# A change to a kernel

A Trainium2 kernel in raw Bass. Each change is traced through the code before it is run; then its result is given, and at the end why.

## The inputs

From the reference program:

~~~python
kernel_name = 'mk_vit_tower_cls_d1_tok_img1024_r4_01a92c'
~~~

The reference program's inputs, by name, type and shape:

~~~text
x: float32 [16, 96, 96, 3]
cls_tok: float32 [1, 1, 256]
L0_tok_W_proj: float32 [256, 768]
L0_tok_b_proj: float32 [256]
L0_tok_pos_emb: float32 [36, 256]
L0_attn_Wq: float32 [256, 256]
L0_attn_Wk: float32 [256, 256]
L0_attn_Wv: float32 [256, 256]
L0_attn_Wo: float32 [256, 256]
L0_attn_bo: float32 [256]
L0_attn_betas: float32 [1, 4, 1, 1]
L0_attn_mem: float32 [4, 64, 64]
L0_attn_z: float32 [4, 64, 1]
L0_ffn_ln_gamma: float32 [256]
L0_ffn_ln_beta: float32 [256]
L0_ffn_router_w: float32 [8, 256]
L0_ffn_w12: float32 [8, 2048, 256]
L0_ffn_w3: float32 [8, 256, 1024]
~~~

## The kernel

This version passes the check below. Parts that the changes do not touch are left out, as marked.

~~~python
from contextlib import ExitStack
import numpy as np
import concourse.bass as bass
from concourse import mybir
F32 = mybir.dt.float32
F32R = mybir.dt.float32r
BF16 = mybir.dt.bfloat16
U32 = mybir.dt.uint32
ALU = mybir.AluOpType
ACT = mybir.ActivationFunctionType
AX_X = mybir.AxisListType.X
P = 128
D = 256
KD = D // P
IMAGES, SIDE, PATCH, CHANNELS = 16, 96, 16, 3
NPATCH = (SIDE // PATCH) ** 2
S = NPATCH + 1
T = IMAGES * S
KE = PATCH * PATCH * CHANNELS // P
IMG_PER_GROUP = P // S
G_ROWS = IMG_PER_GROUP * S
GROUPS = -(-T // G_ROWS)
ROWS = [min(G_ROWS, T - g * G_ROWS) for g in range(GROUPS)]
HEADS, HD = 4, 64
HALF = T // 2
EXPERTS, TOPK = 8, 2
F = 1024
FC = F // P
CAP = -(-T * TOPK * 5 // (4 * EXPERTS))
CW = 192
TAIL = CW - P
PAIRS = EXPERTS // 2
EPS = 1e-5
W12_PARTS = 4
W12_PART = KD * 2 * F // W12_PARTS
FAR = 4096.0
MASKED = -3.0e38
def vit_tower(nc, xT, wpT, pos_cls, bias_rows, wqkvoT, bo, betas, mem_diag, z4, gamma, beta, routerT, w12T, w3T,
              c_mask, c_before, c_ident, c_slots, c_token, c_dup, c_head, out):
    with ExitStack() as ctx:
        def sb(name, shape, dt=F32):
            return ctx.enter_context(nc.sbuf_tensor(name, shape, dt))
# ... lines 43 to 54 stand in the diff
        top = sb("top", [G_ROWS, GROUPS, 8])
        top_i = sb("top_i", [G_ROWS, GROUPS, 8], U32)
        top_f = sb("top_f", [G_ROWS, GROUPS, 8])
        hot0 = sb("hot0", [G_ROWS, GROUPS, EXPERTS])
        hot1 = sb("hot1", [G_ROWS, GROUPS, EXPERTS])
        hot = sb("hot", [G_ROWS, GROUPS, EXPERTS])
        place = sb("place", [G_ROWS, EXPERTS, GROUPS])
        gap = sb("gap", [G_ROWS, GROUPS])
        e1 = sb("e1", [G_ROWS, GROUPS])
        p0 = sb("p0", [G_ROWS, GROUPS])
        p1 = sb("p1", [G_ROWS, GROUPS])
        wt = sb("wt", [G_ROWS, EXPERTS, GROUPS])
        wt1 = sb("wt1", [G_ROWS, EXPERTS, GROUPS])
        info = sb("info", [G_ROWS, EXPERTS, GROUPS, 4], F32R)
        w12 = [sb(f"w12_{b}", [P, KD * 2 * F]) for b in range(2)]
        w3 = [sb(f"w3_{b}", [P, FC * D]) for b in range(2)]
        def split_buffers(b):
            return [sb(f"{n}_{b}", [P, size], F32R) for n, size in
                    (("w12_hi", KD * 2 * F), ("w12_lo", KD * 2 * F), ("w3_hi", FC * D), ("w3_lo", FC * D))]
        w_split = [split_buffers(0)]
# ... lines 75 to 80 stand in the diff
        mask_bf = sb1("mask_bf", [G_ROWS, G_ROWS], BF16)
        mask = sb1("mask", [G_ROWS, G_ROWS])
        before = sb1("before", [G_ROWS, G_ROWS])
        ones = sb1("ones", [G_ROWS, G_ROWS])
        x_flat = sb1("x_flat", [P, GROUPS * KE * G_ROWS])
# ... lines 86 to 91 left out
        wp_sb = sb1("wp_sb", [P, KE, D])
        w_sb = sb1("w_sb", [P, 4, KD, D])
        bo_b = sb1("bo_b", [G_ROWS, D])
        gamma_b = sb1("gamma_b", [G_ROWS, D])
        beta_b = sb1("beta_b", [G_ROWS, D])
        router_sb = sb1("router_sb", [P, KD, EXPERTS])
# ... lines 98 to 103 left out
        h = sb1("h", [G_ROWS, GROUPS, D])
        hn = sb1("hn", [G_ROWS, GROUPS, D])
        hnT = sb1("hnT", [P, KD, T])
        v_sb = sb1("v_sb", [G_ROWS, GROUPS, D])
        qT = sb1("qT", [P, 2, T])
        kT = sb1("kT", [P, 2, T])
        qneg = sb1("qneg", [P, 2, T])
        sqT = sb1("sqT", [P, 2, T])
# ... lines 112 to 114 left out
        denT = sb1("denT", [2 * HEADS, T], F32R)
# ... lines 116 to 123 left out
        xnT = sb1("xnT", [P, 2, KD, G_ROWS])
# ... lines 125 to 129 left out
        rstd1 = sb1("rstd1", [G_ROWS, GROUPS])
        rstd2 = sb1("rstd2", [G_ROWS, GROUPS])
        minus_half = sb1("minus_half", [G_ROWS, 1])
        dense.close()
# ... lines 134 to 148 stand in the diff
        in_pos = sem("in_pos")
        pos_done = sem("pos_done")
        in_attn = sem("in_attn")
        in_ffn = sem("in_ffn")
# ... lines 153 to 189 left out
        h2_stored = sem("h2_stored")
# ... lines 191 to 208 left out
        pick_done = sem("pick_done")
        gather_done = sem("gather_done")
        xb_done = sem("xb_done")
        slots_in_psum = sem("slots_in_psum")
# ... lines 213 to 218 stand in the diff
        w3_hi_done = sem("w3_hi_done")
# ... lines 220 to 226 stand in the diff
        scattered = [sem(f"scattered{n}") for n in range(4)]
        def cols(g):
            return slice(g * G_ROWS, g * G_ROWS + ROWS[g])
        WIDE = [(m, n) for m in range(2) for n in range(2)]
        def half(n):
            return slice(n * HALF, (n + 1) * HALF)
        S_BANK = ((0, 1), (2, 3))
        PT_BANK = 4
        PV_BANK, WO_BANK = 5, 6
        ROUTER_BANK = 7
        PLACE_BANK = 3
        block = ctx.enter_context(nc.Block())
# ... lines 239 to 245 stand in the diff
            sp.sem_inc(hid_lo_done, 4)
            for g in range(GROUPS):
                sp.dma_start(x_sb[:, g, :, :], xT[g]).then_inc(in_x[g], 16)
                if g == 0:
                    sp.dma_start(pos[:, :], pos_cls).then_inc(in_pos, 16)
                    sp.dma_start(bias[:, :], bias_rows).then_inc(in_pos, 16)
            sp.dma_start(mask[:, :], c_mask).then_inc(in_attn, 16)
            sp.dma_start(bo_b[:, :], bo.partition_broadcast(G_ROWS)).then_inc(in_attn, 16)
            sp.dma_start(gate[:, :], betas.partition_broadcast(G_ROWS)).then_inc(in_attn, 16)
            sp.dma_start(z_sb[:, :, :], z4).then_inc(in_attn, 16)
            sp.dma_start(mem_bd[:, :, :], mem_diag).then_inc(in_attn, 16)
            sp.dma_start(head_rows[:, :, :], c_head).then_inc(in_attn, 16)
            for b in range(2):
                sp.dma_start(w12[b][:, :], w12T[b]).then_inc(w12_in[b], 16)
                sp.dma_start(w3[b][:, :], w3T[b]).then_inc(w3_in[b], 16)
                if b == 0:
                    sp.dma_start(gamma_b[:, :], gamma.partition_broadcast(G_ROWS)).then_inc(in_ffn, 16)
                    sp.dma_start(beta_b[:, :], beta.partition_broadcast(G_ROWS)).then_inc(in_ffn, 16)
                    sp.dma_start(router_sb[:, :, :], routerT).then_inc(in_ffn, 16)
                    sp.dma_start(before[:, :], c_before).then_inc(in_ffn, 16)
                    sp.dma_start(slot_iota[:, :], c_slots.partition_broadcast(G_ROWS)).then_inc(in_ffn, 16)
                    sp.dma_start(expert_iota[:, :], c_slots[0:EXPERTS].partition_broadcast(G_ROWS)).then_inc(in_ffn, 16)
                    sp.dma_start(token_plus1[:, :], c_token).then_inc(in_ffn, 16)
                    sp.dma_start(dup_far[:, :], c_dup).then_inc(in_ffn, 16)
            for g in range(GROUPS):
                sp.wait_ge(h2_done, g + 1)
                sp.dma_start(out[g * G_ROWS:g * G_ROWS + ROWS[g], :], h2[0:ROWS[g], g, :]).then_inc(h2_stored, 16)
            with sp.Fori(1, PAIRS) as i:
                for b in range(2):
                    sp.wait_ge(w12_lo_done[0], 4 * i + 2 * (b + 1) - 4)
                    sp.wait_ge(w12_lo_done[1], 4 * i + 2 * (b + 1) - 4)
                    sp.dma_start(w12[b][:, :], w12T[bass.ds(2 * i + b, 1)].rearrange("o p n -> (o p) n")).then_inc(w12_in[b], 16)
                    sp.wait_ge(w3_lo_done, 2 * i + b + 1 - 2)
                    sp.dma_start(w3[b][:, :], w3T[bass.ds(2 * i + b, 1)].rearrange("o p n -> (o p) n")).then_inc(w3_in[b], 16)
            for n in range(4):
                sp.wait_ge(scattered[n], 16 * PAIRS)
            sp.wait_ge(h2_stored, 16 * GROUPS)
        @block.tensor
        def _(pe):
            E_BANK, T_BANK, V_BANK = (0, 1), (2, 3), (4, 5)
            def embed(g):
# ... lines 287 to 291 left out
                o = bank[E_BANK[g % 2]][0:R, 0:D]
                pe.wait_ge(in_x[g], 16)
                for k in range(KE):
                    mm = pe.matmul(o, x_sb[:, g, k, 0:R], wp_sb[:, k, :], start=(k == 0), stop=(k == KE - 1))
                mm.then_inc(embed_done, 1)
            def turn_hn(g):
# ... lines 298 to 303 left out
                for k in range(KD):
                    tr = pe.transpose(bank[T_BANK[g % 2]][:, k * P:k * P + R], hn[0:R, g, k * P:(k + 1) * P], ident[0:R, 0:R])
                tr.then_inc(hnT_in_psum, 1)
            def value(g):
# ... lines 308 to 313 left out
                for k in range(KD):
                    mm = pe.matmul(bank[V_BANK[g % 2]][0:R, 0:D], hnT[:, k, cols(g)], w_sb[:, 2, k, :],
                                   start=(k == 0), stop=(k == KD - 1))
                mm.then_inc(v_in_psum, 1)
# ... lines 318 to 324 left out
            QK_BANK = (0, 1, 6, 7)
            pe.wait_ge(h_copied, GROUPS)
            for which in range(2):
                for n, (m, hf) in enumerate(WIDE):
                    if which == 1:
                        pe.wait_ge(q_done, n + 1)
                    for k in range(KD):
                        mm = pe.matmul(bank[QK_BANK[n]][:, 0:HALF], w_sb[:, which, k, m * P:(m + 1) * P],
                                       hnT[:, k, half(hf)], start=(k == 0), stop=(k == KD - 1))
                    mm.then_inc(qk_in_psum, 1)
            def memory_den():
                pe.wait_ge(v_done, GROUPS)
                for g in range(GROUPS):
                    R = ROWS[g]
                    for m in range(2):
                        if g == 0 or cols(g - 1).stop <= HALF < cols(g).stop:
                            pe.wait_ge(sq_done, (1 if g == 0 else 2) + 2 * m)
                        mm = pe.matmul(bank[4][0:R, g * HEADS:(g + 1) * HEADS], sqT[:, m, cols(g)], z_sb[:, m, :],
                                       start=(m == 0), stop=(m == 1))
                mm.then_inc(den_in_psum, 1)
# ... lines 345 to 362 left out
            def score(g):
# ... lines 364 to 369 left out
                for hd in range(HEADS):
                    rows = slice(HD * (hd % 2), HD * (hd % 2) + HD)
                    mm = pe.matmul(bank[S_BANK[g % 2][hd % 2]][0:R, (hd // 2) * R:(hd // 2 + 1) * R], qT[rows, hd // 2, cols(g)],
                                   kT[rows, hd // 2, cols(g)], start=False, stop=True, skip_group_check=True)
                mm.then_inc(s_in_psum, 1)
# ... lines 375 to 384 left out
            def attend(g):
# ... lines 386 to 389 left out
                for hd in range(HEADS):
                    rows = slice(HD * (hd % 2), HD * (hd % 2) + HD)
                    mm = pe.matmul(bank[PV_BANK][rows, (hd // 2) * R:(hd // 2 + 1) * R],
                                   v_sb[0:R, g, hd * HD:(hd + 1) * HD], probsT[0:R, g % 2, hd, 0:R], start=True, stop=True)
                mm.then_inc(pv_done, 1)
            def project(g):
# ... lines 396 to 399 left out
                for k in range(2):
                    mm = pe.matmul(bank[WO_BANK][0:R, 0:D], aoT[:, g % 2, k, 0:R], w_sb[:, 3, k, :],
                                   start=(k == 0), stop=(k == 1))
                mm.then_inc(wo_done, 1)
            def turn_xn(g):
# ... lines 405 to 408 left out
                for k in range(KD):
                    tr = pe.transpose(bank[ROUTER_BANK][:, k * P:k * P + R], xn[0:R, g, k * P:(k + 1) * P], ident[0:R, 0:R])
                tr.then_inc(xnT_in_psum, 1)
            def route(g):
                R = ROWS[g]
                pe.wait_ge(xnT_done, g + 1)
                for k in range(KD):
                    mm = pe.matmul(bank[ROUTER_BANK][0:R, 2 * P:2 * P + EXPERTS], xnT[:, g % 2, k, 0:R],
                                   router_sb[:, k, :], start=(k == 0), stop=(k == KD - 1))
                mm.then_inc(logits_in_psum, 1)
# ... lines 419 to 430 left out
            for g in range(GROUPS - 1):
                later = GROUPS - 1 - g
                pe.matmul(bank[PLACE_BANK][0:G_ROWS, (g + 1) * EXPERTS:GROUPS * EXPERTS].rearrange("p (g e) -> p g e", e=EXPERTS),
                          ones[:, :], hot[:, g:g + 1, :].broadcast_to([G_ROWS, later, EXPERTS]),
                          start=(g == 0), stop=False, skip_group_check=True)
            pe.wait_ge(hot_done, 2)
            mm = pe.matmul(bank[PLACE_BANK][0:G_ROWS, 0:GROUPS * EXPERTS], before[:, :],
                           hot[:, :, :].rearrange("p g e -> p (g e)"), start=False, stop=True, skip_group_check=True)
            mm.then_inc(count_done, 1)
            def gather(i, b):
                pe.wait_ge(pick_done, 2 * (2 * i + b) + 1)
                for k in range(KD):
                    for part, x in enumerate((xn_hi, xn_lo)):
                        for g in range(GROUPS):
                            if k == 0 and part == 0 and g == GROUPS // 2:
                                pe.wait_ge(pick_done, 2 * (2 * i + b) + 2)
                            R = ROWS[g]
                            mm = pe.matmul(bank[4 + k][:, part * CW:(part + 1) * CW], x[0:R, g, k * P:(k + 1) * P],
                                           pick[0:R, g, :], start=(g == 0), stop=(g == GROUPS - 1))
                    mm.then_inc(gather_done, 1)
            def slot_info(i, b):
                for s in range(2):
                    o = bank[5][:, 2 * CW + 4 * s:2 * CW + 4 * s + 4]
                    for g in range(GROUPS):
                        R = ROWS[g]
                        mm = pe.matmul(o, pick[0:R, g, s * TAIL:s * TAIL + P],
# ... lines 457 to 509 stand in the diff
            act.dma_start(ident[:, :], c_ident).then_inc(in_ident, 16)
            act.dma_start(w_sb[:, :, :, :], wqkvoT).then_inc(in_attn, 16)
            def copy_hnT(g):
                R = ROWS[g]
                act.wait_ge(hnT_in_psum, g + 1)
                act.activation(hnT[:, :, cols(g)], bank[2 + g % 2][:, 0:2 * P].rearrange("p (k c) -> p k c", k=KD)[:, :, 0:R],
                               ACT.Copy).then_inc(hnT_done, 1)
            def copy_v(g):
                R = ROWS[g]
                act.wait_ge(v_in_psum, g + 1)
                act.activation(v_sb[0:R, g, :], bank[4 + g % 2][0:R, 0:D], ACT.Copy).then_inc(v_done, 1)
# ... lines 521 to 526 left out
            act.activation(gate[:, :], gate[:, :], ACT.Exp, scale=-1.0).then_inc(gate_exp, 1)
            QK_BANK = (0, 1, 6, 7)
            for n, (m, hf) in enumerate(WIDE):
                act.wait_ge(qk_in_psum, n + 1)
                act.activation(qT[:, m, half(hf)], bank[QK_BANK[n]][:, 0:HALF], ACT.Copy).then_inc(q_done, 1)
                act.wait_ge(qneg_done, n + 1)
                act.activation(qneg[:, m, half(hf)], qneg[:, m, half(hf)], ACT.Exp).then_inc(qexp_done, 1)
            for n, (m, hf) in enumerate(WIDE):
                act.wait_ge(qk_in_psum, 4 + n + 1)
                act.activation(kT[:, m, half(hf)], bank[QK_BANK[n]][:, 0:HALF], ACT.Copy).then_inc(k_done, 1)
            def split_w12(i, b, parts):
                for n in parts:
                    if n == 0:
                        act.wait_ge(w12_in[b], 16 * i + 16)
                    piece = slice(n * W12_PART, (n + 1) * W12_PART)
                    act.activation(w_split[b][0][:, piece], w12[b][:, piece], ACT.Copy).then_inc(w12_hi_done, 1)
# ... lines 543 to 551 left out
            def copy_probsT(g):
# ... lines 553 to 556 left out
                act.activation(probsT[0:R, g % 2, :, 0:R], bank[PT_BANK][0:R, 0:HEADS * R].rearrange("p (h c) -> p h c", h=HEADS),
                               ACT.Copy).then_inc(pT_done, 1)
            def split_xn(g):
                R = ROWS[g]
                act.wait_ge(xn_done, g + 1)
                act.activation(xn_hi[0:R, g, :], xn[0:R, g, :], ACT.Copy).then_inc(xn_hi_done, 1)
            def copy_xnT(g):
# ... lines 564 to 567 left out
                act.activation(xnT[:, g % 2, :, 0:R], bank[ROUTER_BANK][:, 0:2 * P].rearrange("p (k c) -> p k c", k=KD)[:, :, 0:R],
                               ACT.Copy).then_inc(xnT_done, 1)
            split_w12(0, 0, (0, 1))
            softmax(0)
            act.wait_ge(denT_in_psum, 1)
            first = GROUPS // 2 * G_ROWS
            act.activation(denT[:, 0:first], bank[4][0:2 * HEADS, 0:first], ACT.Copy).then_inc(denT_done, 1)
            act.activation(denT[:, first:T], bank[5][0:2 * HEADS, 0:T - first], ACT.Copy).then_inc(denT_done, 1)
            for n in range(len(WIDE)):
# ... lines 577 to 579 left out
                act.activation(memgate[:, n % 2, :], bank[4 + n % 2][:, 0:HALF], ACT.Copy).then_inc(memgate_done, 1)
            for t in range(GROUPS + 7):
# ... lines 582 to 584 left out
                if t in (2, 3):
                    split_w12(0, 0, (t,))
            act.wait_ge(gap_done, 1)
            act.activation(e1[:, :], gap[:, :], ACT.Exp).then_inc(e1_done, 1)
            def take_tokens(i, b):
                for k in range(KD):
# ... lines 591 to 621 stand in the diff
            def then(ins):
                steps[0] += 1
                ins.then_inc(dve_step, 1)
                dve.wait_ge(dve_step, steps[0])
            dve.memset(minus_half[:, :], -0.5).then_inc(consts_set, 1)
            dve.memset(ones[:, :], 1.0)
            dve.wait_ge(in_ident, 16)
            dve.tensor_copy(ident_bf[:, :], ident[0:G_ROWS, 0:G_ROWS])
# ... lines 630 to 635 left out
            def norm1(g):
                R = ROWS[g]
                dve.wait_ge(rstd1_done, g + 1)
                dve.tensor_scalar(hn[0:R, g, :], h[0:R, g, :], mv1[0:R, g, 0:1], rstd1[0:R, g:g + 1],
                                  ALU.subtract, ALU.mult).then_inc(hn_done, 1)
            for g in range(GROUPS):
# ... lines 642 to 645 left out
                dve.tensor_tensor(h[0:R, g, :], bank[g % 2][0:R, 0:D], pos[0:R, :], ALU.add).then_inc(h_copied, 1)
# ... lines 647 to 649 left out
                dve.tensor_scalar(var1[0:R, g:g + 1], mv1[0:R, g, 1:2], EPS, None, ALU.add).then_inc(var1_done, 1)
# ... lines 651 to 655 left out
            then(dve.tensor_scalar(gate[:, :], gate[:, :], 1.0, None, ALU.add))
            then(dve.reciprocal(gate[:, :], gate[:, :]))
            then(dve.tensor_scalar(keep[:, :], gate[:, :], -1.0, 1.0, ALU.mult, ALU.add))
            for n, (m, hf) in enumerate(WIDE):
                dve.wait_ge(q_done, n + 1)
                dve.tensor_scalar(qneg[:, m, half(hf)], qT[:, m, half(hf)], 0.0, None, ALU.min).then_inc(qneg_done, 1)
            for n, (m, hf) in enumerate(WIDE):
                dve.wait_ge(qexp_done, n + 1)
                dve.scalar_tensor_tensor(out=sqT[:, m, half(hf)], in0=qT[:, m, half(hf)], scalar=0.0,
                                         in1=qneg[:, m, half(hf)], op0=ALU.max, op1=ALU.add).then_inc(sq_done, 1)
            def row_max(g):
# ... lines 667 to 672 left out
                dve.tensor_scalar(negmax[0:R, g, :], negmax[0:R, g, :], -1.0, None, ALU.mult).then_inc(max_done, 1)
            def memory_den():
# ... lines 675 to 677 left out
                dve.tensor_scalar(den2[:, 0:full], bank[4][0:G_ROWS, 0:full], 1e-6, None, ALU.add)
                then(dve.tensor_scalar(den2[0:ROWS[-1], full:full + HEADS], bank[4][0:ROWS[-1], full:full + HEADS], 1e-6, None, ALU.add))
# ... lines 680 to 682 left out
                dve.tensor_tensor(den_split[:, :, 1, :], den[:, :, :], den_split[:, :, 0, :].bitcast(F32),
                                  ALU.subtract).then_inc(den_done, 1)
            def memory_part(n, m, hf):
                dve.wait_ge(memgate_done, n + 1)
                dve.tensor_tensor(memT[:, m, half(hf)], bank[6 + n % 2][:, 0:HALF], memgate[:, n % 2, :], ALU.mult).then_inc(mem_done, 1)
            def normalise(g):
# ... lines 689 to 691 left out
                then(dve.tensor_tensor(psums[0:R, g, :], psums[0:R, g, :], keep[0:R, :], ALU.mult))
                dve.tensor_tensor(probs[0:R, g % 2, :, 0:R], probs[0:R, g % 2, :, 0:R],
                                  psums[0:R, g, :].unsqueeze(2).broadcast_to([R, HEADS, R]), ALU.mult).then_inc(pn_done, 1)
            def add_memory(g):
# ... lines 696 to 701 left out
                dve.tensor_tensor(aoT[:, g % 2, :, 0:R], bank[PV_BANK][:, 0:2 * R].rearrange("p (m c) -> p m c", m=2),
                                  memT[:, :, cols(g)], ALU.add).then_inc(ao_done, 1)
            def residual(g):
# ... lines 705 to 707 left out
                dve.tensor_tensor(h2[0:R, g, :], bank[WO_BANK][0:R, 0:D], h[0:R, g, :], ALU.add).then_inc(h2_done, 1)
                dve.wait_ge(h2_done, g + 1)
                then(dve.bn_stats(stats[0:R, g, :], h2[0:R, g, :]))
                then(dve.bn_aggr(mv2[0:R, g, :], stats[0:R, g, :]))
                dve.tensor_scalar(var2[0:R, g:g + 1], mv2[0:R, g, 1:2], 1.0 + EPS, EPS * EPS, ALU.mult, ALU.add).then_inc(var2_done, 1)
            def norm2(g):
# ... lines 714 to 716 left out
                then(dve.scalar_tensor_tensor(out=xg[0:R, g, :], in0=h2[0:R, g, :], scalar=mv2[0:R, g, 0:1],
                                              in1=gamma_b[0:R, :], op0=ALU.subtract, op1=ALU.mult))
                dve.wait_ge(rstd2_done, g + 1)
                dve.scalar_tensor_tensor(out=xn[0:R, g, :], in0=xg[0:R, g, :], scalar=rstd2[0:R, g:g + 1],
                                         in1=beta_b[0:R, :], op0=ALU.mult, op1=ALU.add).then_inc(xn_done, 1)
            def rank(g):
                R = ROWS[g]
                dve.wait_ge(logits_in_psum, g + 1)
                dve.tensor_scalar(logits[0:R, g, :], bank[ROUTER_BANK][0:R, 2 * P:2 * P + EXPERTS], 1e4, -1e4,
# ... lines 726 to 729 left out
            def choices(g0, g1):
                R, gs = ROWS[g0], slice(g0, g1)
                then(dve.tensor_copy(top_f[:, gs, :], top_i[:, gs, :]))
                hots = expert_iota[:, :].unsqueeze(1).broadcast_to([G_ROWS, g1 - g0, EXPERTS])
                dve.tensor_tensor(hot0[:, gs, :], hots, top_f[:, gs, 0:1].broadcast_to([G_ROWS, g1 - g0, EXPERTS]), ALU.is_equal)
                then(dve.tensor_tensor(hot1[:, gs, :], hots, top_f[:, gs, 1:2].broadcast_to([G_ROWS, g1 - g0, EXPERTS]), ALU.is_equal))
                dve.tensor_tensor(hot[0:R, gs, :], hot0[0:R, gs, :], hot1[0:R, gs, :], ALU.add).then_inc(hot_done, 1)
            def split_w12(i, b):
                for n in range(W12_PARTS // 2, W12_PARTS):
                    dve.wait_ge(w12_hi_done, W12_PARTS * (2 * i + b) + n + 1)
                    piece = slice(n * W12_PART, (n + 1) * W12_PART)
                    yield dve.tensor_tensor(w_split[b][1][:, piece], w12[b][:, piece], w_split[b][0][:, piece].bitcast(F32),
                                            ALU.subtract).then_inc(w12_lo_done[0], 1)
# ... lines 743 to 750 stand in the diff
                                      ALU.is_equal).then_inc(pick_done, 1)
# ... lines 752 to 758 stand in the diff
            for t in range(GROUPS + 7):
                for lag, stage in ((5, residual), (4, add_memory), (1, row_max), (6, rank), (5, norm2), (2, normalise)):
                    if 0 <= t - lag < GROUPS and not (stage == row_max and t - lag < 2):
                        stage(t - lag)
# ... lines 763 to 769 left out
            then(dve.scalar_tensor_tensor(out=place_gp, in0=bank[PLACE_BANK][0:G_ROWS, 0:GROUPS * EXPERTS].rearrange("p (g e) -> p g e", e=EXPERTS),
                                          scalar=1.0, in1=hot[:, :, :], op0=ALU.add, op1=ALU.mult))
            dve.tensor_scalar(place[:, :, :], place[:, :, :], -1.0, None, ALU.add).then_inc(place_done, 1)
            dve.wait_ge(place_done, 1)
            dve.wait_ge(xn_lo_done, GROUPS)
            choose(0, 0)
            dve.tensor_tensor(gap[:, :], top[:, :, 1], top[:, :, 0], ALU.subtract).then_inc(gap_done, 1)
            dve.wait_ge(e1_done, 1)
            then(dve.tensor_scalar(p0[:, :], e1[:, :], 1.0, 1e-12, ALU.add, ALU.add))
            then(dve.reciprocal(p0[:, :], p0[:, :]))
            then(dve.tensor_tensor(p1[:, :], p0[:, :], e1[:, :], ALU.mult))
            wt_gp = wt[:, :, :].rearrange("p e g -> p g e")
            wt1_gp = wt1[:, :, :].rearrange("p e g -> p g e")
            dve.tensor_tensor(wt_gp, hot0[:, :, :], p0[:, :].unsqueeze(2).broadcast_to([G_ROWS, GROUPS, EXPERTS]), ALU.mult)
            then(dve.tensor_tensor(wt1_gp, hot1[:, :, :], p1[:, :].unsqueeze(2).broadcast_to([G_ROWS, GROUPS, EXPERTS]), ALU.mult))
            then(dve.tensor_tensor(wt[:, :, :], wt[:, :, :], wt1[:, :, :], ALU.add))
# ... lines 786 to 835 stand in the diff
            pool.tensor_tensor(pos[:, :], pos[:, :], bias[:, :], ALU.add).then_inc(pos_done, 1)
            pool.wait_ge(consts_set, 1)
            for g in range(GROUPS):
                R = ROWS[g]
                pool.wait_ge(var1_done, g + 1)
                pool.tensor_tensor(rstd1[0:R, g:g + 1], var1[0:R, g:g + 1], minus_half[0:R, :], ALU.pow).then_inc(rstd1_done, 1)
            pool.wait_ge(in_attn, 112)
            for g in range(GROUPS):
# ... lines 844 to 863 stand in the diff
                    pool.wait_ge(var2_done, t + 1)
                    pool.tensor_tensor(rstd2[0:R, t:t + 1], var2[0:R, t:t + 1], minus_half[0:R, :], ALU.pow).then_inc(rstd2_done, 1)
                if t >= 1:
                    split_xn(t - 1)
            def scatter(e, s):
# ... lines 869 to 884 stand in the diff
    mask = np.where(seen, 0, MASKED).astype(np.float32)
    before = (q[:, None] < q[None, :]).astype(np.float32)
    slots = np.arange(CW, dtype=np.float32)
    slots[CAP:] = -2 - np.arange(CW - CAP)
    token = np.minimum(q[:, None] + G_ROWS * np.arange(GROUPS)[None, :] + 1, T).astype(np.float32)
    dup = np.zeros((P, 2), np.float32)
    dup[:P - TAIL, 1] = FAR
# ... lines 892 to 894 left out
    return [mask, before, np.eye(P, dtype=np.float32), slots, token, dup, head.reshape(2 * HEADS, 2, P)]
def kernel(x, cls_tok, L0_tok_W_proj, L0_tok_b_proj, L0_tok_pos_emb, L0_attn_Wq, L0_attn_Wk, L0_attn_Wv, L0_attn_Wo,
# ... lines 897 to 904 left out
    tokens = np.pad(patches, ((0, 0), (1, 0), (0, 0))).reshape(T, -1)
    tokens = np.pad(tokens, ((0, GROUPS * G_ROWS - T), (0, 0))).reshape(GROUPS, G_ROWS, KE, P)
# ... lines 907 to 912 left out
    for n in range(HEADS):
        rows = slice(n % 2 * HD, (n % 2 + 1) * HD)
        mem_diag[rows, n // 2, rows] = mem[n]
        z4[rows, n // 2, n] = z[n, :, 0]
    weights = [np.asarray(w).T for w in (L0_attn_Wq, L0_attn_Wk, L0_attn_Wv, L0_attn_Wo)]
    arrays = [
        tokens.transpose(0, 3, 2, 1),
        to_partitions(np.asarray(L0_tok_W_proj).T, KE),
        np.tile(image_rows, (IMG_PER_GROUP, 1)),
        np.tile(bias_rows, (IMG_PER_GROUP, 1)),
        np.stack([to_partitions(w, KD) for w in weights], axis=1),
        np.asarray(L0_attn_bo), np.asarray(L0_attn_betas).reshape(HEADS), mem_diag, z4,
        np.asarray(L0_ffn_ln_gamma), np.asarray(L0_ffn_ln_beta),
        to_partitions(np.asarray(L0_ffn_router_w).T, KD),
        np.asarray(L0_ffn_w12).transpose(0, 2, 1).reshape(EXPERTS, KD, P, 2 * F).transpose(0, 2, 1, 3).reshape(EXPERTS, P, -1),
        np.asarray(L0_ffn_w3).transpose(0, 2, 1).reshape(EXPERTS, FC, P, D).transpose(0, 2, 1, 3).reshape(EXPERTS, P, -1),
# ... lines 929 to 931 left out
    for n, a in enumerate(arrays):
# ... lines 933 to 935 left out
    args.append(nc.dram_tensor("out", (T, D), F32, kind="ExternalOutput").ap())
    vit_tower(nc, *args)
    r = run_bass_kernel_spmd(nc, [inputs], core_ids=[0])
    return r.results[0]["out"].reshape(IMAGES, S, D)
~~~

## The check

Each version is built for the chip and then run in the instruction-level simulator with its race detector on. The run must end, and the outputs must be finite and agree with the reference within bounds. A version can fail by a data race, a semaphore race, a deadlock, NaN or inf, wrong values, a read of memory that it has not written, or a refusal by the build. The simulator fills memory that was never written with NaN and refuses most reads of bytes that still belong to an earlier tile.

## Change 1, to the kernel above

~~~diff
--- before.py
+++ after.py
@@ -43,12 +43,11 @@
         def sem(name):
             return ctx.enter_context(nc.semaphore(name))
         bank = [ctx.enter_context(nc.psum_tensor(f"bank{i}", [P, 512], F32)) for i in range(8)]
-        ident = sb("ident", [P, P])
         slot_iota = sb("slot_iota", [G_ROWS, CW])
         expert_iota = sb("expert_iota", [G_ROWS, EXPERTS])
         token_plus1 = sb("token_plus1", [G_ROWS, GROUPS])
         dup_far = sb("dup_far", [P, 2])
-        h2 = sb("h2", [G_ROWS, GROUPS, D])
+        h2 = sb("h2", [P, GROUPS, D])
         xn_hi = sb("xn_hi", [G_ROWS, GROUPS, D], F32R)
         xn_lo = sb("xn_lo", [G_ROWS, GROUPS, D], F32R)
         logits = sb("logits", [G_ROWS, GROUPS, EXPERTS])
@@ -75,6 +74,7 @@
         dense = ExitStack()
         def sb1(name, shape, dt=F32):
             return dense.enter_context(nc.sbuf_tensor(name, shape, dt))
+        ident = sb1("ident", [P, P])
         pos = sb1("pos", [G_ROWS, D])
         bias = sb1("bias", [G_ROWS, D])
         ident_bf = sb1("ident_bf", [G_ROWS, G_ROWS], BF16)
@@ -134,15 +134,19 @@
         w_split.append(split_buffers(1))
         pick = sb("pick", [G_ROWS, GROUPS, CW], F32R)
         xb = sb("xb", [P, KD, 2, CW], F32R)
-        sg = sb("sg", [P, 4, CW])
+        hi_lo = sb("hi_lo", [P, 2, CW])
+        gate_sum = sb("gate_sum", [P, 2, CW])
+        up_sum = sb("up_sum", [P, 4, CW])
+        sg = sb("sg", [P, 2, CW])
         hid = sb("hid", [P, 4, CW])
-        hid_hi = sb("hid_hi", [P, FC, CW], F32R)
-        hid_lo = sb("hid_lo", [P, FC, CW], F32R)
+        hid_hi = [sb(f"hid_hi{b}", [P, FC, CW], F32R) for b in range(2)]
+        hid_lo = [sb(f"hid_lo{b}", [P, FC, CW], F32R) for b in range(2)]
+        slot_raw = sb("slot_raw", [P, 2, 4])
         slot_row = sb("slot_row", [P, 2])
         slot_far = sb("slot_far", [P, 2])
-        w_slot = sb("w_slot", [P, 2])
+        w_slot = [sb(f"w_slot{b}", [P, 2]) for b in range(2)]
         slot_token = [sb(f"slot_token{b}", [P, 2], U32) for b in range(2)]
-        yw = [sb(f"yw_{n}", [P, D]) for n in range(4)]
+        yw = [h2[:, n, :] for n in range(4)]
         in_embed = sem("in_embed")
         in_x = [sem(f"in_x{g}") for g in range(GROUPS)]
         in_ident = sem("in_ident")
@@ -213,6 +217,7 @@
         slots_stage = sem("slots_stage")
         slots_done = sem("slots_done")
         gu_done = sem("gu_done")
+        hi_lo_out = sem("hi_lo_out")
         silu_done = sem("silu_done")
         w12_hi_done = sem("w12_hi_done")
         w12_lo_done = [sem(f"w12_lo_done_{who}") for who in ("dve", "pool")]
@@ -220,7 +225,8 @@
         w3_lo_done = sem("w3_lo_done")
         hid_hi_done = sem("hid_hi_done")
         hid_lo_done = sem("hid_lo_done")
-        h_bank = [sem(f"h_bank{n}") for n in range(4)]
+        hid_done = sem("hid_done")
+        summed = [sem(f"summed{n}") for n in range(4)]
         y_done = sem("y_done")
         yw_done = [sem(f"yw_done{s}") for s in range(2)]
         yw_free = [sem(f"yw_free{n}") for n in range(4)]
@@ -239,7 +245,7 @@
         @block.sync
         def _(sp):
             for n in range(4):
-                sp.sem_inc(h_bank[n], 1)
+                sp.sem_inc(summed[n], 1)
                 sp.sem_inc(yw_free[n], 1)
             for s in range(2):
                 sp.sem_inc(yw_done[s], 1)
@@ -457,53 +463,64 @@
                                        info[0:R, bass.ds(2 * i + b, 1), g, :].rearrange("p o c -> p (o c)"),
                                        start=(g == 0), stop=(g == GROUPS - 1))
                 mm.then_inc(slots_in_psum, 1)
-            def gate_up(i, b):
-                hi, lo = (w.rearrange("p (k f) -> p k f", k=KD) for w in (w_split[b][0][:, :], w_split[b][1][:, :]))
+            def weights_ready(i, b):
                 pe.wait_ge(w12_hi_done, W12_PARTS * (2 * i + b + 1))
                 for n in range(2):
                     pe.wait_ge(w12_lo_done[n], W12_PARTS // 2 * (2 * i + b + 1))
-                for fc in range(FC):
-                    pe.wait_ge(h_bank[fc % 4], 2 * (2 * i + b) + fc // 4 + 1)
-                    for part, off in ((0, 0), (1, F)):
-                        o = bank[fc % 4][:, part * CW:part * CW + CW]
-                        ws = slice(off + fc * P, off + (fc + 1) * P)
-                        for k in range(KD):
-                            pe.matmul(o, hi[:, k, ws], xb[:, k, 0, :], start=(k == 0), stop=False)
-                            pe.matmul(o, hi[:, k, ws], xb[:, k, 1, :], start=False, stop=False)
-                            mm = pe.matmul(o, lo[:, k, ws], xb[:, k, 0, :], start=False, stop=(k == KD - 1))
+            def gate_up(i, b, fc):
+                hi, lo = (w.rearrange("p (k f) -> p k f", k=KD) for w in (w_split[b][0][:, :], w_split[b][1][:, :]))
+                for part in range(2):
+                    n = 2 * (fc % 2) + part
+                    pe.wait_ge(summed[n], 4 * (2 * i + b) + fc // 2 + 1)
+                    ws = slice(part * F + fc * P, part * F + (fc + 1) * P)
+                    both, o = bank[n][:, 0:2 * CW], bank[n][:, 0:CW]
+                    for k in range(KD):
+                        tokens = xb[:, k, :, :].rearrange("p s c -> p (s c)")
+                        if k < KD - 1:
+                            pe.matmul(both, hi[:, k, ws], tokens, start=(k == 0), stop=False, skip_group_check=True)
+                            pe.matmul(o, lo[:, k, ws], xb[:, k, 0, :], start=False, stop=False, skip_group_check=True)
+                        else:
+                            pe.matmul(o, lo[:, k, ws], xb[:, k, 0, :], start=False, stop=False, skip_group_check=True)
+                            mm = pe.matmul(both, hi[:, k, ws], tokens, start=False, stop=True, skip_group_check=True)
                     mm.then_inc(gu_done, 1)
-            def down(i, b):
+            def down(e, b, fc):
                 hi, lo = (w.rearrange("p (f d) -> p f d", f=FC) for w in (w_split[b][2][:, :], w_split[b][3][:, :]))
-                pe.wait_ge(w3_hi_done, 2 * i + b + 1)
-                pe.wait_ge(w3_lo_done, 2 * i + b + 1)
+                if fc == 0:
+                    pe.wait_ge(w3_hi_done, e + 1)
+                    pe.wait_ge(w3_lo_done, e + 1)
+                    for s in range(2):
+                        pe.wait_ge(yw_done[s], e + 1)
+                pe.wait_ge(hid_hi_done, FC * e + fc + 1)
+                pe.wait_ge(hid_lo_done, 4 + FC * e + fc + 1)
                 for s in range(2):
-                    pe.wait_ge(yw_done[s], 2 * i + b + 1)
                     o = bank[6 + s][:, 0:D]
                     slots = slice(s * TAIL, s * TAIL + P)
-                    for fc in range(FC):
-                        if s == 0:
-                            pe.wait_ge(hid_hi_done, FC * (2 * i + b) + fc + 1)
-                            pe.wait_ge(hid_lo_done, 4 + FC * (2 * i + b) + fc + 1)
-                        pe.matmul(o, hid_hi[:, fc, slots], hi[:, fc, :], start=(fc == 0), stop=False)
-                        pe.matmul(o, hid_hi[:, fc, slots], lo[:, fc, :], start=False, stop=False)
-                        mm = pe.matmul(o, hid_lo[:, fc, slots], hi[:, fc, :], start=False, stop=(fc == FC - 1))
-                    mm.then_inc(y_done, 1)
-            def expert(i, b, last):
+                    pe.matmul(o, hid_hi[b][:, fc, slots], hi[:, fc, :], start=(fc == 0), stop=False)
+                    pe.matmul(o, hid_hi[b][:, fc, slots], lo[:, fc, :], start=False, stop=False)
+                    mm = pe.matmul(o, hid_lo[b][:, fc, slots], hi[:, fc, :], start=False, stop=(fc == FC - 1))
+                    if fc == FC - 1:
+                        mm.then_inc(y_done, 1)
+            def expert(i, b, first=False, last=False):
                 pe.wait_ge(xb_done, 2 * (2 * i + b) + 2)
                 slot_info(i, b)
-                gate_up(i, b)
+                weights_ready(i, b)
+                for fc in range(FC):
+                    gate_up(i, b, fc)
+                    if not first:
+                        down(2 * i + b - 1, 1 - b, fc)
                 if not last:
                     gather(i + b, 1 - b)
-                down(i, b)
             pe.wait_ge(xn_hi_done, GROUPS)
             pe.wait_ge(xn_lo_done, GROUPS)
             gather(0, 0)
             pe.wait_ge(info_done, 1)
+            expert(0, 0, first=True)
             with pe.Fori(0, PAIRS - 1) as i:
-                expert(i, 0, False)
-                expert(i, 1, False)
-            expert(PAIRS - 1, 0, False)
-            expert(PAIRS - 1, 1, True)
+                expert(i, 1)
+                expert(i + 1, 0)
+            expert(PAIRS - 1, 1, last=True)
+            for fc in range(FC):
+                down(EXPERTS - 1, 1, fc)
         @block.scalar
         def _(act):
             act.dma_start(wp_sb[:, :, :], wpT).then_inc(in_embed, 16)
@@ -591,31 +608,43 @@
                     act.wait_ge(gather_done, 2 * (2 * i + b) + k + 1)
                     act.activation(xb[:, k, :, :], bank[4 + k][:, 0:2 * CW].rearrange("p (b c) -> p b c", b=2),
                                    ACT.Copy).then_inc(xb_done, 1)
-            def expert(i, b, last):
-                for fc in range(FC + 1):
-                    if fc < FC:
-                        act.wait_ge(gu_done, FC * (2 * i + b) + fc + 1)
-                        act.activation(sg[:, fc % 4, :], bank[fc % 4][:, 0:CW], ACT.Silu).then_inc(silu_done, 1)
-                    if fc >= 1:
-                        n = fc - 1
-                        act.wait_ge(h_bank[n % 4], 2 * (2 * i + b) + n // 4 + 2)
-                        act.activation(hid_hi[:, n, :], hid[:, n % 4, :], ACT.Copy).then_inc(hid_hi_done, 1)
-                    if fc % 2 == 0 and fc < FC and not last:
-                        split_w12(i + b, 1 - b, (fc // 2,))
-                if not last:
-                    take_tokens(i + b, 1 - b)
+            def outputs(i, b):
                 act.wait_ge(slots_done, 2 * i + b + 1)
                 for s in range(2):
                     act.wait_ge(y_done, 2 * (2 * i + b) + s + 1)
                     act.wait_ge(yw_free[2 * b + s], i + 1)
-                    act.activation(yw[2 * b + s][:, :], bank[6 + s][:, 0:D], ACT.Copy,
-                                   scale=w_slot[:, s:s + 1]).then_inc(yw_done[s], 1)
+                    act.activation(yw[2 * b + s], bank[6 + s][:, 0:D], ACT.Copy,
+                                   scale=w_slot[b][:, s:s + 1]).then_inc(yw_done[s], 1)
+            def expert(i, b, first=False, last=False):
+                for fc in range(FC + 3):
+                    if fc < FC:
+                        for part in range(2):
+                            n = 2 * (fc % 2) + part
+                            act.wait_ge(gu_done, 2 * FC * (2 * i + b) + 2 * fc + part + 1)
+                            act.wait_ge(summed[2 * ((fc - 1) % 2) + part], 4 * (2 * i + b) + (fc - 1) // 2 + 2)
+                            act.activation(hi_lo[:, part, :], bank[n][:, CW:2 * CW], ACT.Copy).then_inc(hi_lo_out, 1)
+                    if fc >= 3:
+                        n = fc - 3
+                        act.wait_ge(hid_done, FC * (2 * i + b) + n + 1)
+                        act.activation(hid_hi[b][:, n, :], hid[:, n % 4, :], ACT.Copy).then_inc(hid_hi_done, 1)
+                    if 1 <= fc <= FC:
+                        n = fc - 1
+                        act.wait_ge(summed[2 * (n % 2)], 4 * (2 * i + b) + n // 2 + 2)
+                        act.activation(sg[:, n % 2, :], gate_sum[:, n % 2, :], ACT.Silu).then_inc(silu_done, 1)
+                    if fc % 2 == 0 and fc < FC and not last:
+                        split_w12(i + b, 1 - b, (fc // 2,))
+                if not first:
+                    outputs(i + b - 1, 1 - b)
+                if not last:
+                    take_tokens(i + b, 1 - b)
+            act.wait_ge(h2_stored, 16 * GROUPS)
             take_tokens(0, 0)
+            expert(0, 0, first=True)
             with act.Fori(0, PAIRS - 1) as i:
-                expert(i, 0, False)
-                expert(i, 1, False)
-            expert(PAIRS - 1, 0, False)
-            expert(PAIRS - 1, 1, True)
+                expert(i, 1)
+                expert(i + 1, 0)
+            expert(PAIRS - 1, 1, last=True)
+            outputs(PAIRS - 1, 1)
         @block.vector
         def _(dve):
             steps = [0]
@@ -743,8 +772,9 @@
             def split_w3(i, b):
                 dve.wait_ge(w3_in[b], 16 * i + 16)
                 dve.tensor_copy(w_split[b][2][:, :], w3[b][:, :]).then_inc(w3_hi_done, 1)
-            def choose(i, b):
-                for gs in (slice(0, GROUPS // 2), slice(GROUPS // 2, GROUPS)):
+            def choose(i, b, halves=(0, 1)):
+                for part in halves:
+                    gs = (slice(0, GROUPS // 2), slice(GROUPS // 2, GROUPS))[part]
                     n = gs.stop - gs.start
                     dve.tensor_tensor(pick[:, gs, :], slot_iota[:, :].unsqueeze(1).broadcast_to([G_ROWS, n, CW]),
                                       place[:, bass.ds(2 * i + b, 1), gs].rearrange("p o g -> p (o g)").unsqueeze(2).broadcast_to([G_ROWS, n, CW]),
@@ -752,7 +782,6 @@
             memory_den()
             row_max(0)
             row_max(1)
-            split_w3(0, 0)
             for n, (m, hf) in enumerate(WIDE):
                 memory_part(n, m, hf)
             first_w12 = split_w12(0, 0)
@@ -786,50 +815,59 @@
             dve.tensor_copy(info[:, :, :, 0], token_plus1[:, :].unsqueeze(1).broadcast_to([G_ROWS, EXPERTS, GROUPS]))
             then(dve.tensor_copy(info[:, :, :, 1], wt[:, :, :]))
             dve.tensor_tensor(info[:, :, :, 2], wt[:, :, :], info[:, :, :, 1].bitcast(F32), ALU.subtract).then_inc(info_done, 1)
+            def take_slots(i, b):
+                dve.wait_ge(slots_in_psum, 2 * i + b + 1)
+                dve.tensor_copy(slot_raw[:, :, :], bank[5][:, 2 * CW:2 * CW + 8].rearrange("p (n c) -> p n c", c=4)).then_inc(slots_stage, 1)
             def slots(i, b):
                 step = 4 * (2 * i + b)
-                dve.wait_ge(slots_in_psum, 2 * i + b + 1)
                 dve.wait_ge(yw_free[2 * b + 1], i + 1)
-                o = bank[5][:, 2 * CW:2 * CW + 8].rearrange("p (n c) -> p n c", c=4)
-                dve.tensor_copy(slot_row[:, :], o[:, :, 0])
-                dve.tensor_copy(w_slot[:, :], o[:, :, 1]).then_inc(slots_stage, 1)
                 dve.wait_ge(slots_stage, step + 1)
-                dve.tensor_scalar(slot_far[:, :], slot_row[:, :], 0.0, FAR, ALU.is_equal, ALU.mult)
-                dve.tensor_tensor(w_slot[:, :], w_slot[:, :], o[:, :, 2], ALU.add).then_inc(slots_stage, 1)
+                dve.tensor_tensor(w_slot[b][:, :], slot_raw[:, :, 1], slot_raw[:, :, 2], ALU.add)
+                dve.tensor_scalar(slot_far[:, :], slot_raw[:, :, 0], 0.0, FAR, ALU.is_equal, ALU.mult).then_inc(slots_stage, 1)
                 dve.wait_ge(slots_stage, step + 2)
-                dve.scalar_tensor_tensor(out=slot_row[:, :], in0=slot_row[:, :], scalar=-1.0, in1=slot_far[:, :],
+                dve.scalar_tensor_tensor(out=slot_row[:, :], in0=slot_raw[:, :, 0], scalar=-1.0, in1=slot_far[:, :],
                                          op0=ALU.add, op1=ALU.add).then_inc(slots_stage, 1)
                 dve.wait_ge(slots_stage, step + 3)
                 dve.tensor_tensor(slot_row[:, :], slot_row[:, :], dup_far[:, :], ALU.add).then_inc(slots_stage, 1)
                 dve.wait_ge(slots_stage, step + 4)
                 dve.tensor_copy(slot_token[b][:, :], slot_row[:, :]).then_inc(slots_done, 1)
-            def expert(i, b, last):
+            def expert(i, b, first=False, last=False):
                 pieces = None if last else split_w12(i + b, 1 - b)
-                for fc in range(FC + 2):
+                for fc in range(FC + 4):
+                    if 2 <= fc <= FC + 1:
+                        n = fc - 2
+                        dve.wait_ge(hid_lo_done, FC * (2 * i + b) + n + 1)
+                        dve.wait_ge(silu_done, FC * (2 * i + b) + n + 1)
+                        dve.wait_ge(summed[2 * (n % 2) + 1], 4 * (2 * i + b) + n // 2 + 2)
+                        dve.tensor_tensor(hid[:, n % 4, :], sg[:, n % 2, :], up_sum[:, n % 4, :], ALU.mult).then_inc(hid_done, 1)
+                    if fc >= 4:
+                        n = fc - 4
+                        dve.wait_ge(hid_hi_done, FC * (2 * i + b) + n + 1)
+                        dve.tensor_tensor(hid_lo[b][:, n, :], hid[:, n % 4, :], hid_hi[b][:, n, :].bitcast(F32),
+                                          ALU.subtract).then_inc(hid_lo_done, 1)
                     if fc < FC:
-                        dve.wait_ge(hid_lo_done, FC * (2 * i + b) + fc + 1)
-                        dve.wait_ge(silu_done, FC * (2 * i + b) + fc + 1)
-                        dve.tensor_tensor(hid[:, fc % 4, :], sg[:, fc % 4, :], bank[fc % 4][:, CW:2 * CW],
-                                          ALU.mult).then_inc(h_bank[fc % 4], 1)
-                    if fc >= 2:
-                        n = fc - 2
-                        dve.wait_ge(hid_hi_done, FC * (2 * i + b) + n + 1)
-                        dve.tensor_tensor(hid_lo[:, n, :], hid[:, n % 4, :], hid_hi[:, n, :].bitcast(F32),
-                                          ALU.subtract).then_inc(hid_lo_done, 1)
+                        for part, total in enumerate((gate_sum[:, fc % 2, :], up_sum[:, fc % 4, :])):
+                            n = 2 * (fc % 2) + part
+                            dve.wait_ge(hi_lo_out, 2 * FC * (2 * i + b) + 2 * fc + part + 1)
+                            dve.tensor_tensor(total, bank[n][:, 0:CW], hi_lo[:, part, :], ALU.add).then_inc(summed[n], 1)
+                    if fc == 1:
+                        if not first:
+                            dve.wait_ge(yw_done[1], 2 * i + b)
+                        split_w3(i, b)
                     if fc == 0:
+                        take_slots(i, b)
+                    if fc == 6:
                         slots(i, b)
                     if not last:
-                        if fc == 2:
-                            choose(i + b, 1 - b)
-                        if fc == 3:
-                            split_w3(i + b, 1 - b)
+                        if fc in (2, 3):
+                            choose(i + b, 1 - b, (fc - 2,))
                         if fc in (5, 7):
                             next(pieces)
+            expert(0, 0, first=True)
             with dve.Fori(0, PAIRS - 1) as i:
-                expert(i, 0, False)
-                expert(i, 1, False)
-            expert(PAIRS - 1, 0, False)
-            expert(PAIRS - 1, 1, True)
+                expert(i, 1)
+                expert(i + 1, 0)
+            expert(PAIRS - 1, 1, last=True)
         @block.gpsimd
         def _(pool):
             pool.wait_ge(in_pos, 32)
@@ -844,20 +882,21 @@
                 R = ROWS[g]
                 pool.wait_ge(hn_done, g + 1)
                 pool.tensor_tensor(h[0:R, g, :], h[0:R, g, :], bo_b[0:R, :], ALU.add).then_inc(h_bo_done, 1)
-            def split(i, b):
-                for n in range(W12_PARTS // 2):
-                    pool.wait_ge(w12_hi_done, W12_PARTS * (2 * i + b) + n + 1)
-                    piece = slice(n * W12_PART, (n + 1) * W12_PART)
-                    pool.tensor_tensor(w_split[b][1][:, piece], w12[b][:, piece], w_split[b][0][:, piece].bitcast(F32),
-                                       ALU.subtract).then_inc(w12_lo_done[1], 1)
-                pool.wait_ge(w3_hi_done, 2 * i + b + 1)
-                pool.tensor_tensor(w_split[b][3][:, :], w3[b][:, :], w_split[b][2][:, :].bitcast(F32),
+            def split_w12(e, n):
+                pool.wait_ge(w12_hi_done, W12_PARTS * e + n + 1)
+                piece = slice(n * W12_PART, (n + 1) * W12_PART)
+                pool.tensor_tensor(w_split[e % 2][1][:, piece], w12[e % 2][:, piece], w_split[e % 2][0][:, piece].bitcast(F32),
+                                   ALU.subtract).then_inc(w12_lo_done[1], 1)
+            def split_w3(e):
+                pool.wait_ge(w3_hi_done, e + 1)
+                pool.tensor_tensor(w_split[e % 2][3][:, :], w3[e % 2][:, :], w_split[e % 2][2][:, :].bitcast(F32),
                                    ALU.subtract).then_inc(w3_lo_done, 1)
             def split_xn(g):
                 R = ROWS[g]
                 pool.wait_ge(xn_hi_done, g + 1)
                 pool.tensor_tensor(xn_lo[0:R, g, :], xn[0:R, g, :], xn_hi[0:R, g, :].bitcast(F32), ALU.subtract).then_inc(xn_lo_done, 1)
-            split(0, 0)
+            for n in range(W12_PARTS // 2):
+                split_w12(0, n)
             for t in range(GROUPS + 1):
                 if t < GROUPS:
                     R = ROWS[t]
@@ -869,16 +908,23 @@
                 n = 2 * (e % 2) + s
                 pool.wait_ge(yw_done[s], e + 2)
                 pool.indirect_dma_start(out=out, out_offset=bass.IndirectOffsetOnAxis(ap=slot_token[e % 2][:, s:s + 1], axis=0),
-                                        in_=yw[n][:, :], in_offset=None, bounds_check=T - 1, oob_is_err=False,
+                                        in_=yw[n], in_offset=None, bounds_check=T - 1, oob_is_err=False,
                                         compute_op=ALU.add).then_inc(scattered[n], 16)
+            def scatter_end(e, s):
+                n = 2 * (e % 2) + s
                 pool.wait_ge(scattered[n], 16 * (e // 2) + 16)
                 pool.sem_inc(yw_free[n], 1)
             pool.wait_ge(h2_stored, 16 * GROUPS)
-            for e in range(EXPERTS):
-                if e + 1 < EXPERTS:
-                    split((e + 1) // 2, (e + 1) % 2)
+            for e in range(EXPERTS + 2):
                 for s in range(2):
-                    scatter(e, s)
+                    if e >= 2:
+                        scatter(e - 2, s)
+                    if e + 1 < EXPERTS:
+                        split_w12(e + 1, s)
+                    if e >= 2:
+                        scatter_end(e - 2, s)
+                if e < EXPERTS:
+                    split_w3(e)
 def _constants():
     q = np.arange(G_ROWS)
     seen = (q[:, None] // S == q[None, :] // S) & (q[:, None] >= q[None, :])
~~~

### Trace

1. Hunks in order.
 - Buffers: `ident` moves from `sb` to `sb1`; `h2` grows from G_ROWS to P partitions.
 - Late buffers: `hi_lo`, `gate_sum`, `up_sum`, `slot_raw` are new. `sg` halves. `hid_hi`, `hid_lo`, `w_slot` double. `yw` becomes `h2[:, n, :]`.
 - Semaphores: `hi_lo_out`, `hid_done`, `summed[4]` replace `h_bank[4]`; SP primes `summed` with 1.
 - PE: `gate_up` uses one bank per (fc parity, part), with a 384-column matmul; `down` of expert e-1 interleaves with `gate_up` of e.
 - ACT: `outputs` is split off and runs one expert late; there is a `hi_lo` copy and a wait on `h2_stored`.
 - DVE: `take_slots` is split from `slots`, sums are added, `split_w3` moves to fc 1, `choose` is halved.
 - Pool: `scatter` runs two experts late and is split by `scatter_end`.

2. Space, in bytes per partition. Sizes: T=592, GROUPS=6, CW=192. Kept from the start: iotas and small tables 832, `h2`/`xn_hi`/`xn_lo` 18432, logits through info 2784, w12 32768, w3 16384, first split 49152; sum 120352. After `dense.close()`: second split 49152, pick 4608, xb 3072, hi_lo 1536, gate_sum 1536, up_sum 3072, sg 1536, hid 3072, hid_hi 12288, hid_lo 12288, slot tables 80; sum 92240. Total 212592. The Trainium skill's SBUF page gives 224 less 16 KiB usable, about 212992. Rounding each small tensor to 32 bytes adds 208, giving 212800. It fits, barely; a coarser rounding would not, and no printed line shows one. The dense phase moves 512 bytes from one side to the other and does not grow.

3. Can a late buffer overwrite `ident` while PE still reads it? The last reader is `turn_xn(5)`. It leads to `xnT_in_psum`, `xnT_done`, `route`, `rank`, `hot_done`, `count_done`, and only then the first `pick` write. xb, w_split[1] and hi_lo follow `gather_done`. The chain is closed by `pe.wait_ge(xnT_done, g + 1)` and the `logits_in_psum` wait.

4. `yw` over `h2`: ACT's first write is `outputs(0, 0)`. Before it stands `act.wait_ge(h2_stored, 16 * GROUPS)`, so all six stores have landed. DVE's `norm2` reads precede the gathers through `xn_done`. Rows 111 to 127 are filled by the full 128-row activation before the scatter reads them.

5. `gate_up` banks. e=0: fc 0 waits `summed[0]` for 1 (primed), fc 2 for 2, fc 6 for 4; e=1 fc 0 for 5. Each expert adds 4 to each bank. DVE's sum comes after `hi_lo_out`, so `summed` covers both ACT's read and DVE's read of the bank. ACT and DVE never read one bank at once, which the PSUM page's collision rule requires.
 Arithmetic: `both` with start on k=0 writes hi·hi in 0:192 and hi·lo in 192:384; the lo matmul then adds to 0:192; k=1 adds both. The sum of the two halves is the old three-term product. 384 columns fit a bank.

6. `hi_lo[:, part]` reuse: ACT at fc waits `summed[2 * ((fc - 1) % 2) + part]` for `4e + (fc-1)//2 + 2`. At fc 0 that is banks 2 and 3 at 4e+1, all odd sums of earlier experts; at fc 1 banks 0, 1 at 4e+2. Correct at both ends.

7. Small rings. `gate_sum[fc%2]` is rewritten at DVE trip fc, after `hid` n=fc-2 waited `silu_done`, so Silu has read it. `sg[n%2]` is rewritten at ACT trip n+1, after that trip's hid_hi waited `hid_done` for n-2. `hid[n%4]` waits `hid_lo_done` for 8e+n+1 with 4 primed, so subtraction n-4 has finished. `up_sum[fc%4]`: trip fc waits hid_hi of fc-4 before writing. Across experts the tails (ACT to trip 10, DVE to trip 11) drain everything.

8. ACT and DVE cycle? ACT trip fc needs sums(fc-1) and hid(fc-3), from DVE trip fc-1. DVE trip fc needs silu(fc-2), hid_hi(fc-4) from ACT trip fc-1, and hi_lo(fc), which is first in ACT trip fc. No cycle.

9. Double `hid_hi[b]`: written for e while PE reads e-2? ACT's `outputs(e-2)` sits in ACT's expert(e-1) and waits both `y_done`, so reads are over before expert e. DVE's hid_lo follows `hid_hi_done`. Index check: `outputs(i + b - 1, 1 - b)` gives e-1 for b=1 (i, 0) and, called with i+1, b=0, gives (i, 1). The final `outputs(PAIRS - 1, 1)` covers expert 7, as does PE's trailing `down`.

10. Banks 6 and 7: `down(e)` at fc 0 waits both `yw_done` for e+1, which is `outputs(e-1)` finished. For e=0 the priming suffices.

11. w3 splits: does DVE overwrite w_split[b][2] while `down(e-2)` reads? `dve.wait_ge(yw_done[1], 2 * i + b)` is value e, meaning `outputs(e-2)` done. Pool's lo half follows `w3_hi_done`. That output is issued in ACT's expert(e-1), so no cycle. Refill of w3 for e waits `w3_lo_done` e-1, met by pool trip e-2.
 w12 for e+1 is split by ACT in expert e after `gu_done` of e, hence after PE has used the other buffer for e-1.

12. Bank 5: could `gather(e+1)` hit `take_slots(e)`? The gather waits pick_done from DVE fc 2, and take_slots stands earlier at fc 0 on a queue the PSUM page calls strict FIFO. PE also waits on `summed` values that DVE produces after it. Rewriting `pick` after slot_info(e) is covered by the `slots_in_psum` wait.

13. `slots` at fc 6: `slots_stage` reaches 4e+1 from take_slots, then 2, 3, 4. `yw_free[2b+1] >= i+1` means scatter(e-2, 1) ended, and scatter(e-2, 0) before it on pool, so `slot_token[b]` and `w_slot[b]` are free. Pool reaches that in trip e, needing only ACT's w12 parts at fc 0 and 2. DVE at fc 6 is beyond what those require, so it does not block.

14. `take_slots` copies all four columns; `info[..., 3]` has no printed writer. PE already reads it as part of `info[..., g, :]`, so whether it is filled rests on lines left out. The new arithmetic uses columns 0 to 2 only.

15. Pool: each `scatter` is followed by its `scatter_end` before the next scatter, so two accumulating DMAs never overlap. Trips 8 and 9 finish experts 6 and 7; `scattered[n]` ends at 64, as SP expects.

16. Weighing: no cycle, unguarded reuse or wrong index was met. The riskiest new access is `yw` in `h2`, closed by ACT's `h2_stored` wait. Leftover doubts are the narrow margin in space and the unseen writer of `info` column 3. The forecast is a pass.

Verdict before the run: it passes the check (chance of passing: 86 in 100).

### Result

The version passed the check.

## Why change 1 passed

A near version failed with a data race:

~~~text
PsumBankConflict: PSUM bank conflict (core 0): DVE READ(bank5) and the earlier PE WRITE(bank5) both use PSUM bank 5, partitions 0-31, and nothing orders them: the earlier instruction is PE instruction #343 and engine DVE is only synchronized with PE instructions through #320.
Prior Instruction I-627 :  PE Matmult out=[dt.float32@bank5_set:[[512, 128], [1, 192]]] in=[dt.float32r@pick_set+384:[[1152, 111], [1, 192]], dt.float32r@xn_hi_set+640:[[1536, 111], [1, 128]]] start_tensor_calc=False stop_tensor_calc=False tile_size=(128, 128) tile_position=(0, 0) 
[cut]
~~~

From that version to this one:

~~~diff
--- before.py
+++ after.py
@@ -142,4 +142,5 @@
         hid_hi = [sb(f"hid_hi{b}", [P, FC, CW], F32R) for b in range(2)]
         hid_lo = [sb(f"hid_lo{b}", [P, FC, CW], F32R) for b in range(2)]
+        slot_raw = sb("slot_raw", [P, 2, 4])
         slot_row = sb("slot_row", [P, 2])
         slot_far = sb("slot_far", [P, 2])
@@ -815,16 +816,15 @@
             then(dve.tensor_copy(info[:, :, :, 1], wt[:, :, :]))
             dve.tensor_tensor(info[:, :, :, 2], wt[:, :, :], info[:, :, :, 1].bitcast(F32), ALU.subtract).then_inc(info_done, 1)
+            def take_slots(i, b):
+                dve.wait_ge(slots_in_psum, 2 * i + b + 1)
+                dve.tensor_copy(slot_raw[:, :, :], bank[5][:, 2 * CW:2 * CW + 8].rearrange("p (n c) -> p n c", c=4)).then_inc(slots_stage, 1)
             def slots(i, b):
                 step = 4 * (2 * i + b)
-                dve.wait_ge(slots_in_psum, 2 * i + b + 1)
                 dve.wait_ge(yw_free[2 * b + 1], i + 1)
-                o = bank[5][:, 2 * CW:2 * CW + 8].rearrange("p (n c) -> p n c", c=4)
-                dve.tensor_copy(slot_row[:, :], o[:, :, 0])
-                dve.tensor_copy(w_slot[b][:, :], o[:, :, 1]).then_inc(slots_stage, 1)
                 dve.wait_ge(slots_stage, step + 1)
-                dve.tensor_scalar(slot_far[:, :], slot_row[:, :], 0.0, FAR, ALU.is_equal, ALU.mult)
-                dve.tensor_tensor(w_slot[b][:, :], w_slot[b][:, :], o[:, :, 2], ALU.add).then_inc(slots_stage, 1)
+                dve.tensor_tensor(w_slot[b][:, :], slot_raw[:, :, 1], slot_raw[:, :, 2], ALU.add)
+                dve.tensor_scalar(slot_far[:, :], slot_raw[:, :, 0], 0.0, FAR, ALU.is_equal, ALU.mult).then_inc(slots_stage, 1)
                 dve.wait_ge(slots_stage, step + 2)
-                dve.scalar_tensor_tensor(out=slot_row[:, :], in0=slot_row[:, :], scalar=-1.0, in1=slot_far[:, :],
+                dve.scalar_tensor_tensor(out=slot_row[:, :], in0=slot_raw[:, :, 0], scalar=-1.0, in1=slot_far[:, :],
                                          op0=ALU.add, op1=ALU.add).then_inc(slots_stage, 1)
                 dve.wait_ge(slots_stage, step + 3)
@@ -855,4 +855,6 @@
                             dve.wait_ge(yw_done[1], 2 * i + b)
                         split_w3(i, b)
+                    if fc == 0:
+                        take_slots(i, b)
                     if fc == 6:
                         slots(i, b)
~~~

The easiest place to break is PSUM bank 5. It holds the slot table in `2 * CW` to `2 * CW + 8`, and `gather` writes `bank[4 + k]`, so k=1 lands there for the next expert. PE waits for `pick_done` before that gather. In this version `take_slots` runs at fc 0, ahead of `choose` at fc 2 and 3 on the same DVE queue, which the PSUM page calls strict FIFO, so the `pick_done` wait also orders the bank read before the gather. The rest of `slots` reads only SBUF.

The near version read bank 5 inside `slots` at fc 6, after both `choose` halves. PE's last `gate_up` (fc 7) needs only sums of fc 5, so nothing held the gather back until the fc 6 reads. The message fits: a DVE READ of bank5 against a PE write of 192 columns, with `pick_set+384` and `xn_hi_set+640`, that is g=2, k=1 of the gather. The DVE instruction is cut, but in the expert phase the printed DVE code reads bank 5 only at the three reads of `o` in `slots`.

The rule is the PSUM page's: two engines must not touch one bank and quadrant at once; the message shows the checker enforcing it by ordering.

On a chip. No chip run of this version is shown, and a pass in the simulator leaves that open.

The trace in hindsight. The forecast was right. Step 12 decided it: `take_slots` precedes the `choose` that releases the gather, which orders the bank 5 read and the gather that the near version's message shows unordered. One false step. Step 13 says Pool reaches `scatter_end(e-2, 1)` "needing only ACT's w12 parts at fc 0 and 2". Pool also waits on `yw_done[s]` for `outputs(e-2)` and, in trip e-1, on `w3_hi_done` reaching e; both belong to expert e-1, before DVE's fc 6, so no cycle follows. Step 16 named `yw` as the riskiest access rather than bank 5. Step 14 rested on left-out lines, and step 2 on an unprinted rounding. The pass shows only that the buffers fit in the build and that `info` column 3 did no harm in the simulator.

To carry over. When a PSUM read is moved later in an engine's stream, check that it still precedes, on that queue, the increment that releases the next write to the same bank; copying the bytes to SBUF early keeps that order.
